# A change to a kernel

A Trainium2 kernel in raw Bass. Each change is traced through the code before it is run; then its result is given, and at the end why.

## The inputs

From the reference program:

~~~python
kernel_name = 'mk_perceiver_d1_seqx_r2_0fbcc1'
~~~

The reference program's inputs, by name, type and shape:

~~~text
x: float32 [1, 256, 512]
ctx_1024: float32 [1, 25088, 512]
L0_xattn_Wk: float32 [512, 512]
L0_xattn_Wv: float32 [512, 512]
L0_xattn_bv: float32 [512]
L0_xattn_Wq: float32 [512, 512]
L0_xattn_bq: float32 [512]
L0_xattn_Wo: float32 [512, 512]
L0_xattn_bo: float32 [512]
L0_attn_W1: float32 [512, 512]
L0_attn_W2: float32 [512, 512]
L0_attn_bias: float32 [512]
L0_attn_embeddings_table: float32 [21, 512]
L0_ffn_router_w: float32 [8, 512]
L0_ffn_expert_bias: float32 [8]
L0_ffn_w1: float32 [8, 1024, 512]
L0_ffn_w3: float32 [8, 1024, 512]
L0_ffn_w2: float32 [8, 512, 1024]
L0_ffn_sw1: float32 [2, 1024, 512]
L0_ffn_sw3: float32 [2, 1024, 512]
L0_ffn_sw2: float32 [2, 512, 1024]
~~~

## The kernel

This version passes the check below. Parts that the changes do not touch are left out, as marked.

~~~python
from contextlib import ExitStack
import math
import concourse.bass as bass
from concourse import mybir
P = 128
F32 = mybir.dt.float32
F16 = mybir.dt.float16
U32 = mybir.dt.uint32
ALU = mybir.AluOpType
ACT = mybir.ActivationFunctionType
AX = mybir.AxisListType
D = 512
DC = D // P
TOK = 256
TB = TOK // P
KEYS = 25088
KT = 7
GK = KT * P
NG = KEYS // GK
HALF = GK // 2
PAIRS = 4
TAPS = 21
NE = 8
NS = 2
NX = NS + NE
ND = NS + 3
NC = NX - ND
HID = 1024
HB = HID // P
HH = HID // 2
PIECE = 2048
PIECES = 3 * 4096 // PIECE
RAW = 3
SC = 1.0 / math.sqrt(D)
LN_P = 12 * math.log(2.0)
WSC = 64.0
EPS = 1e-5
def need(eng, sem, count):
    if not (isinstance(count, int) and count <= 0):
        eng.wait_ge(sem, count)
def perceiver_kernel(nc, x, ctx_nat, ctx_t, wmats, bq, bv, bo, bias, table, router, ebias, wexp, out):
    with ExitStack() as keep:
        def sb(name, shape, dt, stack=keep):
            return stack.enter_context(nc.sbuf_tensor(name, shape, dt))
        def sem(name):
            return keep.enter_context(nc.semaphore(name))
        ident = sb("ident", [P, P], F32)
        x_sb = sb("x_sb", [P, TB, D], F32)
        x1 = sb("x1", [P, TB, D], F32)
        acc = sb("acc", [P, TB, D], F32)
        bo_b = sb("bo_b", [P, D], F32)
        bias_b = sb("bias_b", [P, D], F32)
        ebias_b = sb("ebias_b", [P, NE], F32)
        bq_sb = sb("bq_sb", [P, DC], F32)
        bv_sb = sb("bv_sb", [P, DC], F32)
        table_sb = sb("table_sb", [P, DC, TAPS], F32)
        router_sb = sb("router_sb", [P, DC, NE], F32)
        stats = sb("stats", [P, TB, 6], F32)
        mv = sb("mv", [P, TB, 2], F32)
        var_e = sb("var_e", [P, TB], F32)
        std = sb("std", [P, TB], F32)
        rstd = sb("rstd", [P, TB], F32)
# ... lines 63 to 69 left out
        rden = sb("rden", [P, TB], F32)
# ... lines 71 to 94 left out
        wts = sb("wts", [P, 4, DC, D], F32, old)
# ... lines 96 to 100 left out
        xgh = sb("xgh", [P, DC, P], F16)
        xgl = sb("xgl", [P, DC, P], F16)
# ... lines 103 to 110 left out
        att = ExitStack()
# ... lines 112 to 119 left out
        pTl = sb("pTl", [P, KT, TOK], F16, att)
        qTh = sb("qTh", [P, DC, TOK], F16, att)
        qTl = sb("qTl", [P, DC, TOK], F16, att)
        att.close()
        wraw = sb("wraw", [P, RAW, PIECE], F32)
        wh = sb("wh", [P, 2, PIECES, PIECE], F16)
        wl = sb("wl", [P, 2, PIECES, PIECE], F16)
        t1 = sb("t1", [P, DC, TOK], F32)
        t2 = sb("t2", [P, DC, TOK], F32)
        xpad = sb("xpad", [P, DC, TAPS - 1 + TOK], F32)
        macc = sb("macc", [P, TB, D], F32)
        xTh = sb("xTh", [P, DC, TOK], F16)
        xTl = sb("xTl", [P, DC, TOK], F16)
        sil = sb("sil", [P, 2, TOK], F32)
        hf = sb("hf", [P, 2, TOK], F32)
        hh = sb("hh", [P, 4, TOK], F16)
        hl = sb("hl", [P, 4, TOK], F16)
        xn = prob[:, :, 0:D]
        xnT = rawN[:, 1, 0:2, :].rearrange("p a (b t) -> p (a b) t", t=TOK)
        qpT = rawN[:, 1, 2:4, :].rearrange("p a (b t) -> p (a b) t", t=TOK)
        ps = keep.enter_context(nc.psum_tensor("ps", [P, 8, 512], F32))
        psS = ps[:, 0:4, :]
        psT = ps[:, 4:6, :]
        psO = ps[:, 6:8, :]
        def cols(bank):
            return ps[:, bank:bank + 2, :].rearrange("p a (b t) -> p (a b) t", t=TOK)
        def w13(t, par, m):
# ... lines 147 to 149 left out
        s_x = sem("s_x")
        s_wqk = sem("s_wqk")
        s_small = sem("s_small")
# ... lines 153 to 156 left out
        s_ident = sem("s_ident")
        s_iota = sem("s_iota")
        s_init = sem("s_init")
        s_ln = sem("s_ln")
        s_std = sem("s_std")
        s_pe = sem("s_pe")
        s_ev = sem("s_ev")
        s_qh = sem("s_qh")
        s_ql = sem("s_ql")
        s_hiT = sem("s_hiT")
        s_loT = sem("s_loT")
# ... lines 168 to 178 left out
        s_PV = sem("s_PV")
        s_acc = sem("s_acc")
        s_den = sem("s_den")
        s_mid = sem("s_mid")
        s_zt = sem("s_zt")
        s_zero = sem("s_zero")
        s_gap = sem("s_gap")
# ... lines 186 to 196 left out
        s_xg = sem("s_xg")
        s_xgh = sem("s_xgh")
        s_xgl = sem("s_xgl")
# ... lines 200 to 211 left out
        s_wlo = sem("s_wlo")
# ... lines 213 to 221 left out
        PAIR_TILES = [(0, 2), (2, 4), (4, 6), (6, 7)]
# ... lines 223 to 225 left out
        def _(sp):
# ... lines 227 to 234 left out
            def load_t(g, slot):
                sp.dma_start(rawT[:, slot], ctx_t[g]).then_inc(s_rawT[slot], 16)
            def load_n(g, slot):
                sp.dma_start(rawN[:, slot], ctx_nat[g]).then_inc(s_rawN[slot], 16)
            def split_t(count):
                sp.wait_ge(s_hiT, 4 * count)
                sp.wait_ge(s_loT, 4 * count)
            def split_n(count):
                sp.wait_ge(s_hiN, 4 * count)
                sp.wait_ge(s_loN, 4 * count)
            load_t(0, 0)
            load_n(0, 0)
            load_t(1, 1)
            split_t(1)
            load_t(2, 0)
            sp.wait_ge(s_qh, 1)
            sp.wait_ge(s_ql, 1)
            load_n(1, 1)
            split_t(2)
            load_t(3, 1)
            split_n(1)
            load_n(2, 0)
            for m in range(2):
                sp.dma_start(wts[:, m], wmats[2 + m]).then_inc(s_wvo, 16)
            for m in range(2):
                sp.dma_start(wts[:, 2 + m], wmats[4 + m]).then_inc(s_w12, 16)
# ... lines 261 to 293 left out
        def _(pool):
            nc.gpsimd.memset(ident[:], 0.0).then_inc(s_ident, 1)
            pool.wait_ge(s_ident, 1)
            nc.gpsimd.affine_select(out=ident[:], in_=ident[:], compare_op=ALU.not_equal, fill=1.0, base=0,
                                    pattern=[[-1, P]], channel_multiplier=1).then_inc(s_ident, 1)
            nc.gpsimd.iota(iota8[:], pattern=[[1, NE]], base=0, channel_multiplier=0,
                           allow_small_or_imprecise_dtypes=True).then_inc(s_iota, 1)
            nc.gpsimd.memset(comb[:, :, 0:NS], 1.0 / (WSC * WSC)).then_inc(s_iota, 1)
            nc.gpsimd.iota(iota_s[:], pattern=[[1, P]], base=0, channel_multiplier=0,
                           allow_small_or_imprecise_dtypes=True).then_inc(s_iota, 1)
            nc.gpsimd.memset(ones16[:], 1.0).then_inc(s_iota, 1)
            pool.wait_ge(s_iota, 4)
            nc.gpsimd.affine_select(out=before16[:], in_=ones16[:], compare_op=ALU.is_gt, fill=0.0, base=0,
                                    pattern=[[1, P]], channel_multiplier=-1).then_inc(s_iota, 1)
            pool.wait_ge(s_ident, 2)
            nc.gpsimd.tensor_copy(ident16[:], ident[:]).then_inc(s_iota, 1)
        @block.scalar
        def _(act):
            def root(n):
                act.wait_ge(s_ln, 6 * n + 4)
                nc.scalar.activation(std[:], var_e[:], ACT.Sqrt).then_inc(s_std, 1)
            def hi_t(g, par, c):
                nc.scalar.activation(cTh[:, par, c], rawT[:, par, c], ACT.Copy).then_inc(s_hiT, 1)
            def hi_n(par, j):
                a, b = PAIR_TILES[j]
                nc.scalar.activation(cNh[:, par, a:b], rawN[:, par, a:b], ACT.Copy).then_inc(s_hiN, 1)
            def landed(sems, g, par):
                act.wait_ge(sems[par], (g - par) * 8 + 16)
            def softmax(n, par):
                act.wait_ge(s_ref, 2 * n + 2)
# ... lines 324 to 330 left out
            def prob_hi(g, j):
                a, b = PAIR_TILES[j]
                act.wait_ge(s_T, PAIRS * g + j + 1)
                nc.scalar.activation(pTh[:, a:b], psT[:, j % 2, 0:(b - a) * TOK].rearrange("p (a t) -> p a t", t=TOK),
                                     ACT.Copy).then_inc(s_pth, 1)
            root(0)
            landed(s_rawT, 0, 0)
            for c in range(DC):
                hi_t(0, 0, c)
            act.wait_ge(s_pe, 3)
            nc.scalar.activation(qTh[:], cols(4), ACT.Copy).then_inc(s_qh, 1)
            landed(s_rawN, 0, 0)
            for j in range(PAIRS):
                hi_n(0, j)
# ... lines 345 to 348 left out
            def step(g, par, more_t=True, more=True):
                need(act, s_PV, 2 * g)
                for j in (0, 1):
                    prob_hi(g, j)
                if more_t:
                    landed(s_rawT, g + 2, par)
                    act.wait_ge(s_S, 2 * g + 2)
                    for c in range(DC):
                        hi_t(g + 2, par, c)
                for j in (2, 3):
                    prob_hi(g, j)
                if more:
                    landed(s_rawN, g + 1, 1 - par)
                    for j in (0, 1):
                        hi_n(1 - par, j)
                    softmax(g + 1, 1 - par)
                    for j in (2, 3):
                        hi_n(1 - par, j)
# ... lines 367 to 372 left out
            step(NG - 1, 1, more_t=False, more=False)
            def split_hi(e, par, k):
                act.wait_ge(s_wraw[k % RAW], 32 * e + 16 * (k // RAW) + 16)
                nc.scalar.activation(wh[:, par, k], wraw[:, k % RAW], ACT.Copy, scale=WSC).then_inc(s_whi, 1)
            act.wait_ge(s_PV, 2 * NG)
            for k in range(4):
                split_hi(0, 0, k)
            act.wait_ge(s_pe, 5)
            for c in range(DC):
                nc.scalar.activation(t2[:, c], cols(2)[:, c], ACT.Identity, bias=bv_sb[:, c:c + 1]).then_inc(s_zt, 1)
            root(1)
            for k in range(4, PIECES):
                split_hi(0, 0, k)
            root(2)
            act.wait_ge(s_pe, 10)
            nc.scalar.activation(xTh[:], cols(0), ACT.Copy).then_inc(s_qh, 1)
            def silu(i, slot):
                act.wait_ge(s_H, i + 1)
                need(act, s_h, i - 1)
                nc.scalar.activation(sil[:, slot % 2], ps[:, slot, 0:TOK], ACT.Silu, scale=1.0 / WSC).then_inc(s_sil, 1)
            def hidden_hi(i, slot):
                act.wait_ge(s_h, i + 1)
                need(act, s_h2, i - 3)
                nc.scalar.activation(hh[:, slot], hf[:, slot % 2], ACT.Copy).then_inc(s_hh, 1)
            def expert(e, par):
                for b in range(HB):
                    i = HB * e + b
                    silu(i, b % 4)
                    if (e, b) == (0, 0):
                        act.wait_ge(s_gap, 1)
                        nc.scalar.activation(pr[:, :, 1:2], pr[:, :, 0:1], ACT.Exp).then_inc(s_gexp, 1)
                    if (e, b) == (0, 1):
                        nc.scalar.activation(xnh[:], acc[:], ACT.Copy).then_inc(s_xnh, 1)
                    if b >= 2:
                        if b == 2:
                            need(act, s_h2, HB * e)
                        split_hi(e + 1, 1 - par, b - 2)
                    hidden_hi(i, b % 4)
            for e in range(ND):
                expert(e, e % 2)
            def gathered_hi(r, bank):
                act.wait_ge(s_xg, r + 1)
                nc.scalar.activation(xgh[:], ps[:, bank, :].rearrange("p (c t) -> p c t", t=P), ACT.Copy)\
                    .then_inc(s_xgh, 1)
            def gathered(r):
                e, par = ND + r, (ND + r) % 2
                def half(h):
                    act.wait_ge(s_c1, 2 * r + h + 1)
                    need(act, s_cp, 2 * (r - 1) + h + 1)
                    nc.scalar.activation(csil[:, h], ps[:, 2 * h, :], ACT.Silu, scale=1.0 / WSC).then_inc(s_csil, 1)
                def hidden(h):
                    act.wait_ge(s_cT, 2 * r + h + 1)
                    nc.scalar.activation(chh[:, 4 * h:4 * h + 4], ps[:, 4 + h, :].rearrange("p (c t) -> p c t", t=P),
                                         ACT.Copy).then_inc(s_chh, 1)
                def split(k):
                    if r < NC - 1:
                        split_hi(e + 1, 1 - par, k)
                if r == 0:
                    act.wait_ge(s_h2, HB * ND)
                else:
                    act.wait_ge(s_cY, r)
                split(0)
                split(1)
                half(0)
                split(2)
                hidden(0)
                split(3)
                half(1)
                split(4)
                hidden(1)
                if r < NC - 1:
                    gathered_hi(r + 1, 4)
                split(5)
                act.wait_ge(s_cY, r + 1)
                nc.scalar.activation(yh[:], ps[:, 6, :], ACT.Copy, scale=1.0 / WSC).then_inc(s_yh, 1)
            gathered_hi(0, 6)
            for r in range(NC):
                gathered(r)
        @block.vector
        def _(dve):
            V = nc.vector
            def norm(n, src, dst):
                for b in range(TB):
                    V.bn_stats(stats[:, b], src[:, b]).then_inc(s_ln, 1)
                dve.wait_ge(s_ln, 6 * n + 2)
                for b in range(TB):
                    last = V.bn_aggr(mv[:, b], stats[:, b])
                last.then_inc(s_ln, 1)
                dve.wait_ge(s_ln, 6 * n + 3)
                V.tensor_scalar(var_e[:], mv[:, :, 1], EPS, None, ALU.add).then_inc(s_ln, 1)
                dve.wait_ge(s_std, n + 1)
                V.reciprocal(rstd[:], std[:]).then_inc(s_ln, 1)
                dve.wait_ge(s_ln, 6 * n + 5)
                for b in range(TB):
                    last = V.tensor_scalar(dst[:, b], src[:, b], mv[:, b, 0:1], rstd[:, b:b + 1],
                                           ALU.subtract, ALU.mult)
                last.then_inc(s_ln, 1)
            def lo_t(g, par, c):
                dve.wait_ge(s_hiT, 4 * g + c + 1)
                V.tensor_tensor(cTl[:, par, c], rawT[:, par, c], cTh[:, par, c], ALU.subtract).then_inc(s_loT, 1)
            def lo_n(g, par, j):
                a, b = PAIR_TILES[j]
                dve.wait_ge(s_hiN, 4 * g + j + 1)
                V.tensor_tensor(cNl[:, par, a:b], rawN[:, par, a:b], cNh[:, par, a:b], ALU.subtract).then_inc(s_loN, 1)
            def reference_max(n, par):
                for b in range(TB):
# ... lines 479 to 490 left out
            def accumulate(g, par):
# ... lines 492 to 497 left out
                for b in range(TB):
                    dve.wait_ge(s_PV, 2 * g + b + 1)
                    V.scalar_tensor_tensor(acc[:, b], acc[:, b], alpha[:, par, b:b + 1], psO[:, b],
                                           ALU.mult, ALU.add).then_inc(s_acc, 1)
            V.memset(mx[:], -1e30).then_inc(s_init, 1)
            V.memset(den[:], 0.0).then_inc(s_init, 1)
            V.memset(acc[:], 0.0).then_inc(s_init, 1)
            dve.wait_ge(s_x, 16)
            norm(0, x_sb, xn)
            dve.wait_ge(s_pe, 1)
            V.tensor_copy(xnT, cols(4)).then_inc(s_ev, 1)
            dve.wait_ge(s_pe, 2)
            dve.wait_ge(s_small, 16 * 7)
            for c in range(DC):
                last = V.tensor_scalar(qpT[:, c], cols(6)[:, c], bq_sb[:, c:c + 1], None, ALU.add)
            last.then_inc(s_ev, 1)
            for c in range(DC):
                lo_t(0, 0, c)
            for b in range(TB):
                last = V.tensor_tensor(x1[:, b], x_sb[:, b], bo_b[:], ALU.add)
            last.then_inc(s_init, 1)
            dve.wait_ge(s_qh, 1)
            V.tensor_tensor(qTl[:], cols(4), qTh[:], ALU.subtract).then_inc(s_ql, 1)
            for j in range(PAIRS):
                lo_n(0, 0, j)
            dve.wait_ge(s_init, 3)
            reference_max(0, 0)
            for c in range(DC):
                lo_t(1, 1, c)
            def step(g, par, more_t=True, more=True):
                for j in (0, 1):
                    prob_lo(g, j)
                if more_t:
                    for c in (0, 1, 2):
                        lo_t(g + 2, par, c)
                for j in (2, 3):
                    prob_lo(g, j)
                if more_t:
                    lo_t(g + 2, par, 3)
                if more:
                    reference_max(g + 1, 1 - par)
                    for j in range(PAIRS):
                        lo_n(g + 1, 1 - par, j)
                accumulate(g, par)
# ... lines 542 to 547 left out
            step(NG - 1, 1, more_t=False, more=False)
            def split_lo(e, par, k):
                dve.wait_ge(s_whi, PIECES * e + k + 1)
                V.scalar_tensor_tensor(wl[:, par, k], wraw[:, k % RAW], WSC, wh[:, par, k],
                                       ALU.mult, ALU.subtract).then_inc(s_wlo, 1)
            steps = [0]
            def done(ins):
                steps[0] += 1
                ins.then_inc(s_mid, 1)
                dve.wait_ge(s_mid, steps[0])
            dve.wait_ge(s_den, 2 * NG)
            done(V.reciprocal(rden[:], den[:]))
            dve.wait_ge(s_acc, 2 * NG)
            for b in range(TB):
                last = V.tensor_scalar(acc[:, b], acc[:, b], rden[:, b:b + 1], None, ALU.mult)
            last.then_inc(s_ev, 1)
            done(V.memset(xpad[:, :, 0:TAPS - 1], 0.0))
            dve.wait_ge(s_pe, 4)
            V.tensor_copy(t1[:], cols(0)).then_inc(s_ev, 1)
            for k in range(4):
                split_lo(0, 0, k)
            dve.wait_ge(s_pe, 6)
            done(V.tensor_tensor(x1[:], x1[:], ps[:, 4:6, :], ALU.add))
            norm(1, x1, acc)
            dve.wait_ge(s_pe, 7)
            V.tensor_copy(xpad[:, :, TAPS - 1:], cols(0)).then_inc(s_ev, 1)
            dve.wait_ge(s_ev, 5)
            for j in range(1, TAPS):
                for c in range(DC):
                    src = xpad[:, c, TAPS - 1 - j:TAPS - 1 - j + TOK]
                    tap = table_sb[:, c, j:j + 1]
                    if j == 1:
                        last = V.tensor_scalar(t1[:, c], src, tap, None, ALU.mult)
                    else:
                        dve.wait_ge(s_zero, DC * (j - 2) + c + 1)
                        last = V.scalar_tensor_tensor(t1[:, c], src, tap, t1[:, c], ALU.mult, ALU.add)
                    last.then_inc(s_zero, 1)
            for b in range(TB):
                last = V.tensor_tensor(x1[:, b], x1[:, b], bias_b[:], ALU.add)
            done(last)
            for k in range(4, PIECES):
                split_lo(0, 0, k)
            dve.wait_ge(s_pe, 9)
            done(V.tensor_tensor(macc[:], x1[:], ps[:, 2:4, :], ALU.add))
            norm(2, macc, acc)
            dve.wait_ge(s_qh, 2)
            V.tensor_tensor(xTl[:], cols(0), xTh[:], ALU.subtract).then_inc(s_ql, 1)
            V.tensor_copy(t2[:], cols(0)).then_inc(s_ev, 1)
            def route_top():
                dve.wait_ge(s_pe, 11)
                for b in range(TB):
                    last = V.tensor_tensor(logits[:, b], ps[:, 6, NE * b:NE * b + NE], ebias_b[:], ALU.add)
                done(last)
# ... lines 601 to 651 left out
            def route_places_t():
                dve.wait_ge(s_placeT, 1)
                V.tensor_copy(placeT[:, 0:4], ps[:, 6, :].bitcast(F16).rearrange("p (r t) -> p r t", t=TOK))\
                    .then_inc(s_placed, 1)
                V.tensor_copy(placeT[:, 4], ps[:, 7, 0:TOK // 2].bitcast(F16)).then_inc(s_placed, 1)
            def rows_lo():
                dve.wait_ge(s_xnh, 1)
                V.tensor_tensor(xnl[:], acc[:], xnh[:], ALU.subtract).then_inc(s_xnl, 1)
            routing = {(0, 0): route_top, (0, 1): route_weights, (0, 2): rows_lo, (0, 5): route_order,
                       (0, 6): route_mine, (1, 4): route_places, (2, 4): route_places_t}
            def product(i, slot):
                dve.wait_ge(s_sil, i + 1)
# ... lines 664 to 683 left out
            def expert(e, par):
                for b in range(HB):
                    i = HB * e + b
                    if e > 0 and b == 2:
                        combine(e - 1)
                    product(i, b % 4)
                    if (e, b) in routing:
                        routing[e, b]()
                    if b >= 2:
                        split_lo(e + 1, 1 - par, b - 2)
                    hidden_lo(i, b % 4)
            for e in range(ND):
                expert(e, e % 2)
            def gathered_lo(r, bank):
                dve.wait_ge(s_xg, r + 1)
                V.tensor_copy(xgl[:], ps[:, bank, :].rearrange("p (c t) -> p c t", t=P)).then_inc(s_xgl, 1)
            def gathered(r):
                e, par = ND + r, (ND + r) % 2
                def half(h):
                    dve.wait_ge(s_csil, 2 * r + h + 1)
                    need(dve, s_cT, 2 * (r - 1) + h + 1)
                    V.tensor_tensor(ch[:, h], csil[:, h], ps[:, 2 * h + 1, :], ALU.mult).then_inc(s_cp, 1)
                def hidden(h):
                    dve.wait_ge(s_chh, 2 * r + h + 1)
                    V.tensor_tensor(chl[:, 4 * h:4 * h + 4], ps[:, 4 + h, :].rearrange("p (c t) -> p c t", t=P),
                                    chh[:, 4 * h:4 * h + 4], ALU.subtract).then_inc(s_chl, 1)
                def split(k):
                    if r < NC - 1:
                        split_lo(e + 1, 1 - par, k)
                if r == 0:
                    combine(ND - 1)
                split(0)
                split(1)
                half(0)
                if r > 0:
                    combine(e - 1)
                split(2)
                hidden(0)
                split(3)
                half(1)
                split(4)
                hidden(1)
                if r < NC - 1:
                    gathered_lo(r + 1, 7)
                split(5)
                dve.wait_ge(s_yh, r + 1)
                V.scalar_tensor_tensor(yl[:], ps[:, 6, :], 1.0 / WSC, yh[:], ALU.mult, ALU.subtract).then_inc(s_yl, 1)
            gathered_lo(0, 7)
            for r in range(NC):
                gathered(r)
            combine(NX - 1)
        @block.tensor
        def _(pe):
            mm = nc.tensor.matmul
            def transpose_rows(bank, src):
                for c in range(DC):
                    for b in range(TB):
                        last = nc.tensor.transpose(cols(bank)[:, c, b * P:(b + 1) * P], src[:, b, c * P:(c + 1) * P],
                                                   ident[:])
                last.then_inc(s_pe, 1)
            def project_t(bank, w, src):
                for o in range(DC):
                    for c in range(DC):
                        last = mm(cols(bank)[:, o], wts[:, w, c, o * P:(o + 1) * P], src[:, c],
                                  start=(c == 0), stop=(c == DC - 1))
                last.then_inc(s_pe, 1)
            def project(bank, w, src, first=True, final=True):
                for b in range(TB):
                    for c in range(DC):
                        last = mm(ps[:, bank + b, :], src(c, b), wts[:, w, c, :],
                                  start=(first and c == 0), stop=(final and c == DC - 1))
                last.then_inc(s_pe, 1)
            def scores(n, par, b):
                for c in range(DC):
                    for q, k in ((qTh, cTh), (qTh, cTl), (qTl, cTh)):
# ... lines 759 to 768 left out
                                                   prob[:, q, t * P:(t + 1) * P], ident[:])
                last.then_inc(s_T, 1)
            pe.wait_ge(s_ident, 2)
            pe.wait_ge(s_ln, 6)
            transpose_rows(4, xn)
            pe.wait_ge(s_ev, 1)
            pe.wait_ge(s_wqk, 32)
            project_t(6, 0, xnT)
            pe.wait_ge(s_ev, 2)
            project_t(4, 1, qpT)
            pe.wait_ge(s_qh, 1)
            pe.wait_ge(s_ql, 1)
            pe.wait_ge(s_hiT, 4)
            pe.wait_ge(s_loT, 4)
            for b in range(TB):
                scores(0, 0, b)
            def step(g, par, more=True):
                pe.wait_ge(s_exp, 2 * g + 2)
                need(pe, s_ptl, PAIRS * g)
# ... lines 788 to 814 left out
            step(NG - 3, 1)
            step(NG - 2, 0)
            step(NG - 1, 1, more=False)
            pe.wait_ge(s_ev, 3)
            transpose_rows(0, acc)
            pe.wait_ge(s_ev, 4)
            pe.wait_ge(s_wvo, 32)
            project_t(2, 0, t1)
            pe.wait_ge(s_zt, DC)
            project(4, 1, lambda c, b: t2[:, c, b * P:(b + 1) * P])
            pe.wait_ge(s_ln, 12)
            transpose_rows(0, acc)
            pe.wait_ge(s_ev, 5)
            pe.wait_ge(s_w12, 32)
            for b in range(TB):
                for c in range(DC):
                    last = mm(ps[:, 2 + b, :], xpad[:, c, TAPS - 1 + b * P:TAPS - 1 + (b + 1) * P], wts[:, 2, c, :],
                              start=(c == 0), stop=False)
            last.then_inc(s_pe, 1)
            for c in range(DC):
                pe.wait_ge(s_zero, DC * (TAPS - 2) + c + 1)
                for b in range(TB):
                    last = mm(ps[:, 2 + b, :], t1[:, c, b * P:(b + 1) * P], wts[:, 3, c, :],
                              start=False, stop=(c == DC - 1))
            last.then_inc(s_pe, 1)
            pe.wait_ge(s_ln, 18)
            transpose_rows(0, acc)
            pe.wait_ge(s_ev, 6)
            for b in range(TB):
                for c in range(DC):
                    last = mm(ps[:, 6, NE * b:NE * b + NE], t2[:, c, b * P:(b + 1) * P], router_sb[:, c],
                              start=(c == 0), stop=(c == DC - 1))
            last.then_inc(s_pe, 1)
            pe.wait_ge(s_qh, 2)
            pe.wait_ge(s_ql, 2)
            def first(e, par, b):
                i = HB * e + b
                if b == 0:
                    pe.wait_ge(s_whi, PIECES * e + 4)
                    pe.wait_ge(s_wlo, PIECES * e + 4)
                need(pe, s_h, i - 3)
                for m in range(2):
                    for c in range(DC):
                        for w, xt in ((wh, xTh), (wh, xTl), (wl, xTh)):
                            last = mm(ps[:, b % 4, m * TOK:(m + 1) * TOK], w13(w, par, m)[:, c, b * P:(b + 1) * P],
                                      xt[:, c], start=(c == 0 and w is wh and xt is xTh),
                                      stop=(c == DC - 1 and w is wl))
                last.then_inc(s_H, 1)
# ... lines 863 to 908 left out
            def expert(e, par):
                for b in range(2, HB + 2):
                    if b < HB:
                        first(e, par, b)
                    elif e < ND - 1:
                        first(e + 1, 1 - par, b - HB)
                    if (e, b) in routing:
                        routing[e, b]()
                    second(e, par, b - 2)
# ... lines 918 to 969 left out
                    gather(r + 1, 4, 7)
                output(1).then_inc(s_cY, 1)
            first(0, 0, 0)
            first(0, 0, 1)
            for e in range(ND):
                expert(e, e % 2)
            for r in range(NC):
                gathered(r)
            scatter(NC - 1)
def kernel(**inputs):
# ... lines 980 to 1007 left out
    args, ins = [], {}
    for name, v in arrays.items():
        ins[f"{name}_dram"] = np.ascontiguousarray(v)
        args.append(nc.dram_tensor(f"{name}_dram", v.shape, mybir.dt.from_np(v.dtype), kind="ExternalInput").ap())
    args.append(nc.dram_tensor("out_dram", a["x"].shape, F32, kind="ExternalOutput").ap())
# ... lines 1013 to 1016 left out
~~~

## The check

Each version is built for the chip and then run in the instruction-level simulator with its race detector on. The run must end, and the outputs must be finite and agree with the reference within bounds. A version can fail by a data race, a semaphore race, a deadlock, NaN or inf, wrong values, a read of memory that it has not written, or a refusal by the build. The simulator fills memory that was never written with NaN and refuses most reads of bytes that still belong to an earlier tile. The race detector takes semaphore waits and drains, with what follows from them, as order. Queue order serves between TensorE's matmuls and transposes, except in the row-tile case below; on another engine it does not order a compute instruction's write after an earlier compute instruction's read, whatever the distance. It also counts as data races, when nothing orders them, two engines on one PSUM bank and 32-partition quadrant, reads included; two matmuls from different row tiles of one tiling mode into one bank and quadrant; and two Pool instructions in which different Q7 cores both read or both write the same 16 partitions, the cores being counted from each operand's start partition. A wait on an engine's compute instruction covers its earlier compute instructions. Most reads of SBUF or PSUM bytes last written under another tensor's name are refused, padding included.

## Change 1, to the kernel above

~~~diff
--- before.py
+++ after.py
@@ -20,6 +20,7 @@
 HALF = GK // 2
 PAIRS = 4
 TAPS = 21
+PE_TAPS = [(3, j) for j in range(1, TAPS)] + [(2, j) for j in range(TAPS - 5, TAPS)]
 NE = 8
 NS = 2
 NX = NS + NE
@@ -120,10 +121,10 @@
         pTl = sb("pTl", [P, KT, TOK], F16, att)
         qTh = sb("qTh", [P, DC, TOK], F16, att)
         qTl = sb("qTl", [P, DC, TOK], F16, att)
+        diag = sb("diag", [P, len(PE_TAPS), P], F32, att)
         att.close()
         wraw = sb("wraw", [P, RAW, PIECE], F32)
         wh = sb("wh", [P, 2, PIECES, PIECE], F16)
-        wl = sb("wl", [P, 2, PIECES, PIECE], F16)
         t1 = sb("t1", [P, DC, TOK], F32)
         t2 = sb("t2", [P, DC, TOK], F32)
         xpad = sb("xpad", [P, DC, TAPS - 1 + TOK], F32)
@@ -134,6 +135,7 @@
         hf = sb("hf", [P, 2, TOK], F32)
         hh = sb("hh", [P, 4, TOK], F16)
         hl = sb("hl", [P, 4, TOK], F16)
+        wl = sb("wl", [P, 2, PIECES, PIECE], F16)
         xn = prob[:, :, 0:D]
         xnT = rawN[:, 1, 0:2, :].rearrange("p a (b t) -> p (a b) t", t=TOK)
         qpT = rawN[:, 1, 2:4, :].rearrange("p a (b t) -> p (a b) t", t=TOK)
@@ -157,10 +159,17 @@
         s_ident = sem("s_ident")
         s_iota = sem("s_iota")
         s_init = sem("s_init")
-        s_ln = sem("s_ln")
+        s_dve = sem("s_dve")
+        s_var = sem("s_var")
         s_std = sem("s_std")
+        s_norm = sem("s_norm")
         s_pe = sem("s_pe")
         s_ev = sem("s_ev")
+        s_eva = sem("s_eva")
+        s_res = sem("s_res")
+        s_diag = sem("s_diag")
+        s_xh = sem("s_xh")
+        s_xl = sem("s_xl")
         s_qh = sem("s_qh")
         s_ql = sem("s_ql")
         s_hiT = sem("s_hiT")
@@ -179,7 +188,6 @@
         s_PV = sem("s_PV")
         s_acc = sem("s_acc")
         s_den = sem("s_den")
-        s_mid = sem("s_mid")
         s_zt = sem("s_zt")
         s_zero = sem("s_zero")
         s_gap = sem("s_gap")
@@ -247,8 +255,8 @@
             load_t(1, 1)
             split_t(1)
             load_t(2, 0)
-            sp.wait_ge(s_qh, 1)
-            sp.wait_ge(s_ql, 1)
+            sp.wait_ge(s_qh, 2)
+            sp.wait_ge(s_ql, 2)
             load_n(1, 1)
             split_t(2)
             load_t(3, 1)
@@ -307,11 +315,22 @@
                                     pattern=[[1, P]], channel_multiplier=-1).then_inc(s_iota, 1)
             pool.wait_ge(s_ident, 2)
             nc.gpsimd.tensor_copy(ident16[:], ident[:]).then_inc(s_iota, 1)
+            pool.wait_ge(s_x, 16)
+            pool.wait_ge(s_small, 16 * 7)
+            for b in range(TB):
+                nc.gpsimd.tensor_tensor(x1[:, b], x_sb[:, b], bo_b[:], ALU.add).then_inc(s_res, 1)
+            for n, (c, j) in enumerate(PE_TAPS):
+                nc.gpsimd.tensor_scalar(diag[:, n], ident[:], table_sb[:, c, j:j + 1], None, ALU.mult)\
+                    .then_inc(s_diag, 1)
+            for b in range(TB):
+                pool.wait_ge(s_norm, 2 * TB)
+                nc.gpsimd.tensor_tensor(x1[:, b], x1[:, b], bias_b[:], ALU.add).then_inc(s_res, 1)
         @block.scalar
         def _(act):
-            def root(n):
-                act.wait_ge(s_ln, 6 * n + 4)
-                nc.scalar.activation(std[:], var_e[:], ACT.Sqrt).then_inc(s_std, 1)
+            def root(m):
+                act.wait_ge(s_var, m + 1)
+                nc.scalar.activation(std[:, m % TB:m % TB + 1], var_e[:, m % TB:m % TB + 1], ACT.Sqrt)\
+                    .then_inc(s_std, 1)
             def hi_t(g, par, c):
                 nc.scalar.activation(cTh[:, par, c], rawT[:, par, c], ACT.Copy).then_inc(s_hiT, 1)
             def hi_n(par, j):
@@ -334,11 +353,20 @@
                 nc.scalar.activation(pTh[:, a:b], psT[:, j % 2, 0:(b - a) * TOK].rearrange("p (a t) -> p a t", t=TOK),
                                      ACT.Copy).then_inc(s_pth, 1)
             root(0)
+            root(1)
+            act.wait_ge(s_pe, 2)
+            nc.scalar.activation(xnT[:, 2:4], cols(4)[:, 2:4], ACT.Copy).then_inc(s_eva, 1)
             landed(s_rawT, 0, 0)
             for c in range(DC):
                 hi_t(0, 0, c)
-            act.wait_ge(s_pe, 3)
-            nc.scalar.activation(qTh[:], cols(4), ACT.Copy).then_inc(s_qh, 1)
+            act.wait_ge(s_small, 16 * 7)
+            act.wait_ge(s_pe, 4)
+            for c in (2, 3):
+                last = nc.scalar.activation(qpT[:, c], cols(6)[:, c], ACT.Identity, bias=bq_sb[:, c:c + 1])
+            last.then_inc(s_eva, 1)
+            for h in range(2):
+                act.wait_ge(s_pe, 5 + h)
+                nc.scalar.activation(qTh[:, 2 * h:2 * h + 2], cols(4)[:, 2 * h:2 * h + 2], ACT.Copy).then_inc(s_qh, 1)
             landed(s_rawN, 0, 0)
             for j in range(PAIRS):
                 hi_n(0, j)
@@ -375,17 +403,28 @@
                 act.wait_ge(s_wraw[k % RAW], 32 * e + 16 * (k // RAW) + 16)
                 nc.scalar.activation(wh[:, par, k], wraw[:, k % RAW], ACT.Copy, scale=WSC).then_inc(s_whi, 1)
             act.wait_ge(s_PV, 2 * NG)
-            for k in range(4):
-                split_hi(0, 0, k)
-            act.wait_ge(s_pe, 5)
+            split_hi(0, 0, 0)
+            act.wait_ge(s_pe, 8)
+            nc.scalar.activation(t1[:, 2:4], cols(0)[:, 2:4], ACT.Copy).then_inc(s_eva, 1)
+            split_hi(0, 0, 1)
+            split_hi(0, 0, 2)
             for c in range(DC):
+                act.wait_ge(s_pe, 9 + c // 2)
                 nc.scalar.activation(t2[:, c], cols(2)[:, c], ACT.Identity, bias=bv_sb[:, c:c + 1]).then_inc(s_zt, 1)
-            root(1)
-            for k in range(4, PIECES):
-                split_hi(0, 0, k)
+            split_hi(0, 0, 3)
             root(2)
-            act.wait_ge(s_pe, 10)
-            nc.scalar.activation(xTh[:], cols(0), ACT.Copy).then_inc(s_qh, 1)
+            split_hi(0, 0, 4)
+            root(3)
+            act.wait_ge(s_pe, 14)
+            nc.scalar.activation(xpad[:, 2:4, TAPS - 1:], cols(0)[:, 2:4], ACT.Copy).then_inc(s_eva, 1)
+            split_hi(0, 0, 5)
+            act.wait_ge(s_pe, 15)
+            nc.scalar.activation(t1[:, 3], ps[:, 6, 0:TOK], ACT.Copy).then_inc(s_eva, 1)
+            root(4)
+            root(5)
+            for h in range(2):
+                act.wait_ge(s_pe, 19 + h)
+                nc.scalar.activation(xTh[:, 2 * h:2 * h + 2], cols(0)[:, 2 * h:2 * h + 2], ACT.Copy).then_inc(s_xh, 1)
             def silu(i, slot):
                 act.wait_ge(s_H, i + 1)
                 need(act, s_h, i - 1)
@@ -398,10 +437,10 @@
                 for b in range(HB):
                     i = HB * e + b
                     silu(i, b % 4)
-                    if (e, b) == (0, 0):
+                    if (e, b) == (0, 1):
                         act.wait_ge(s_gap, 1)
                         nc.scalar.activation(pr[:, :, 1:2], pr[:, :, 0:1], ACT.Exp).then_inc(s_gexp, 1)
-                    if (e, b) == (0, 1):
+                    if (e, b) == (0, 2):
                         nc.scalar.activation(xnh[:], acc[:], ACT.Copy).then_inc(s_xnh, 1)
                     if b >= 2:
                         if b == 2:
@@ -410,10 +449,12 @@
                     hidden_hi(i, b % 4)
             for e in range(ND):
                 expert(e, e % 2)
-            def gathered_hi(r, bank):
+            def gathered_rows(r, bank_h, bank_l):
                 act.wait_ge(s_xg, r + 1)
-                nc.scalar.activation(xgh[:], ps[:, bank, :].rearrange("p (c t) -> p c t", t=P), ACT.Copy)\
+                nc.scalar.activation(xgh[:], ps[:, bank_h, :].rearrange("p (c t) -> p c t", t=P), ACT.Copy)\
                     .then_inc(s_xgh, 1)
+                nc.scalar.activation(xgl[:], ps[:, bank_l, :].rearrange("p (c t) -> p c t", t=P), ACT.Copy)\
+                    .then_inc(s_xgl, 1)
             def gathered(r):
                 e, par = ND + r, (ND + r) % 2
                 def half(h):
@@ -441,32 +482,37 @@
                 split(4)
                 hidden(1)
                 if r < NC - 1:
-                    gathered_hi(r + 1, 4)
+                    gathered_rows(r + 1, 4, 7)
                 split(5)
                 act.wait_ge(s_cY, r + 1)
                 nc.scalar.activation(yh[:], ps[:, 6, :], ACT.Copy, scale=1.0 / WSC).then_inc(s_yh, 1)
-            gathered_hi(0, 6)
+            gathered_rows(0, 6, 7)
             for r in range(NC):
                 gathered(r)
         @block.vector
         def _(dve):
             V = nc.vector
-            def norm(n, src, dst):
-                for b in range(TB):
-                    V.bn_stats(stats[:, b], src[:, b]).then_inc(s_ln, 1)
-                dve.wait_ge(s_ln, 6 * n + 2)
-                for b in range(TB):
+            steps = [0]
+            def done(ins):
+                steps[0] += 1
+                ins.then_inc(s_dve, 1)
+                dve.wait_ge(s_dve, steps[0])
+            def norm(m, blocks, src, dst):
+                for b in blocks:
+                    last = V.bn_stats(stats[:, b], src[:, b])
+                done(last)
+                for b in blocks:
                     last = V.bn_aggr(mv[:, b], stats[:, b])
-                last.then_inc(s_ln, 1)
-                dve.wait_ge(s_ln, 6 * n + 3)
-                V.tensor_scalar(var_e[:], mv[:, :, 1], EPS, None, ALU.add).then_inc(s_ln, 1)
-                dve.wait_ge(s_std, n + 1)
-                V.reciprocal(rstd[:], std[:]).then_inc(s_ln, 1)
-                dve.wait_ge(s_ln, 6 * n + 5)
-                for b in range(TB):
-                    last = V.tensor_scalar(dst[:, b], src[:, b], mv[:, b, 0:1], rstd[:, b:b + 1],
-                                           ALU.subtract, ALU.mult)
-                last.then_inc(s_ln, 1)
+                done(last)
+                for b in blocks:
+                    V.tensor_scalar(var_e[:, b:b + 1], mv[:, b, 1:2], EPS, None, ALU.add).then_inc(s_var, 1)
+                dve.wait_ge(s_std, m + len(blocks))
+                for b in blocks:
+                    last = V.reciprocal(rstd[:, b:b + 1], std[:, b:b + 1])
+                done(last)
+                for b in blocks:
+                    V.tensor_scalar(dst[:, b], src[:, b], mv[:, b, 0:1], rstd[:, b:b + 1],
+                                    ALU.subtract, ALU.mult).then_inc(s_norm, 1)
             def lo_t(g, par, c):
                 dve.wait_ge(s_hiT, 4 * g + c + 1)
                 V.tensor_tensor(cTl[:, par, c], rawT[:, par, c], cTh[:, par, c], ALU.subtract).then_inc(s_loT, 1)
@@ -503,21 +549,20 @@
             V.memset(den[:], 0.0).then_inc(s_init, 1)
             V.memset(acc[:], 0.0).then_inc(s_init, 1)
             dve.wait_ge(s_x, 16)
-            norm(0, x_sb, xn)
+            norm(0, (0, 1), x_sb, xn)
             dve.wait_ge(s_pe, 1)
-            V.tensor_copy(xnT, cols(4)).then_inc(s_ev, 1)
-            dve.wait_ge(s_pe, 2)
+            V.tensor_copy(xnT[:, 0:2], cols(4)[:, 0:2]).then_inc(s_ev, 1)
             dve.wait_ge(s_small, 16 * 7)
-            for c in range(DC):
+            dve.wait_ge(s_pe, 3)
+            for c in (0, 1):
                 last = V.tensor_scalar(qpT[:, c], cols(6)[:, c], bq_sb[:, c:c + 1], None, ALU.add)
             last.then_inc(s_ev, 1)
             for c in range(DC):
                 lo_t(0, 0, c)
-            for b in range(TB):
-                last = V.tensor_tensor(x1[:, b], x_sb[:, b], bo_b[:], ALU.add)
-            last.then_inc(s_init, 1)
-            dve.wait_ge(s_qh, 1)
-            V.tensor_tensor(qTl[:], cols(4), qTh[:], ALU.subtract).then_inc(s_ql, 1)
+            for h in range(2):
+                dve.wait_ge(s_qh, h + 1)
+                V.tensor_tensor(qTl[:, 2 * h:2 * h + 2], cols(4)[:, 2 * h:2 * h + 2], qTh[:, 2 * h:2 * h + 2],
+                                ALU.subtract).then_inc(s_ql, 1)
             for j in range(PAIRS):
                 lo_n(0, 0, j)
             dve.wait_ge(s_init, 3)
@@ -550,51 +595,57 @@
                 dve.wait_ge(s_whi, PIECES * e + k + 1)
                 V.scalar_tensor_tensor(wl[:, par, k], wraw[:, k % RAW], WSC, wh[:, par, k],
                                        ALU.mult, ALU.subtract).then_inc(s_wlo, 1)
-            steps = [0]
-            def done(ins):
-                steps[0] += 1
-                ins.then_inc(s_mid, 1)
-                dve.wait_ge(s_mid, steps[0])
             dve.wait_ge(s_den, 2 * NG)
             done(V.reciprocal(rden[:], den[:]))
             dve.wait_ge(s_acc, 2 * NG)
             for b in range(TB):
-                last = V.tensor_scalar(acc[:, b], acc[:, b], rden[:, b:b + 1], None, ALU.mult)
-            last.then_inc(s_ev, 1)
-            done(V.memset(xpad[:, :, 0:TAPS - 1], 0.0))
-            dve.wait_ge(s_pe, 4)
-            V.tensor_copy(t1[:], cols(0)).then_inc(s_ev, 1)
+                V.tensor_scalar(acc[:, b], acc[:, b], rden[:, b:b + 1], None, ALU.mult).then_inc(s_ev, 1)
+            V.memset(xpad[:, :, 0:TAPS - 1], 0.0).then_inc(s_zero, 1)
+            dve.wait_ge(s_pe, 7)
+            V.tensor_copy(t1[:, 0:2], cols(0)[:, 0:2]).then_inc(s_ev, 1)
             for k in range(4):
                 split_lo(0, 0, k)
-            dve.wait_ge(s_pe, 6)
-            done(V.tensor_tensor(x1[:], x1[:], ps[:, 4:6, :], ALU.add))
-            norm(1, x1, acc)
-            dve.wait_ge(s_pe, 7)
-            V.tensor_copy(xpad[:, :, TAPS - 1:], cols(0)).then_inc(s_ev, 1)
-            dve.wait_ge(s_ev, 5)
-            for j in range(1, TAPS):
-                for c in range(DC):
-                    src = xpad[:, c, TAPS - 1 - j:TAPS - 1 - j + TOK]
-                    tap = table_sb[:, c, j:j + 1]
-                    if j == 1:
-                        last = V.tensor_scalar(t1[:, c], src, tap, None, ALU.mult)
-                    else:
-                        dve.wait_ge(s_zero, DC * (j - 2) + c + 1)
-                        last = V.scalar_tensor_tensor(t1[:, c], src, tap, t1[:, c], ALU.mult, ALU.add)
-                    last.then_inc(s_zero, 1)
+            dve.wait_ge(s_res, TB)
             for b in range(TB):
-                last = V.tensor_tensor(x1[:, b], x1[:, b], bias_b[:], ALU.add)
-            done(last)
-            for k in range(4, PIECES):
-                split_lo(0, 0, k)
-            dve.wait_ge(s_pe, 9)
-            done(V.tensor_tensor(macc[:], x1[:], ps[:, 2:4, :], ALU.add))
-            norm(2, macc, acc)
-            dve.wait_ge(s_qh, 2)
-            V.tensor_tensor(xTl[:], cols(0), xTh[:], ALU.subtract).then_inc(s_ql, 1)
+                dve.wait_ge(s_pe, 11 + b)
+                done(V.tensor_tensor(x1[:, b], x1[:, b], ps[:, 4 + b, :], ALU.add))
+                norm(TB + b, (b,), x1, acc)
+                if b == 0:
+                    split_lo(0, 0, 4)
+            dve.wait_ge(s_pe, 13)
+            V.tensor_copy(xpad[:, 0:2, TAPS - 1:], cols(0)[:, 0:2]).then_inc(s_ev, 1)
+            dve.wait_ge(s_ev, 6)
+            dve.wait_ge(s_eva, 4)
+            dve.wait_ge(s_zero, 1)
+            order_dve = [(c, j) for j in range(1, TAPS) for c in (0, 1)]
+            order_dve += [(2, j) for j in range(1, TAPS) if (2, j) not in PE_TAPS]
+            step_of = {}
+            for n, (c, j) in enumerate(order_dve):
+                src = xpad[:, c, TAPS - 1 - j:TAPS - 1 - j + TOK]
+                tap = table_sb[:, c, j:j + 1]
+                if j == 1:
+                    last = V.tensor_scalar(t1[:, c], src, tap, None, ALU.mult)
+                else:
+                    dve.wait_ge(s_zero, step_of[c])
+                    last = V.scalar_tensor_tensor(t1[:, c], src, tap, t1[:, c], ALU.mult, ALU.add)
+                last.then_inc(s_zero, 1)
+                step_of[c] = n + 2
+            dve.wait_ge(s_pe, 16)
+            dve.wait_ge(s_zero, step_of[2])
+            V.tensor_tensor(t1[:, 2], t1[:, 2], ps[:, 7, 0:TOK], ALU.add).then_inc(s_zero, 1)
+            dve.wait_ge(s_res, 2 * TB)
+            for b in range(TB):
+                dve.wait_ge(s_pe, 17 + b)
+                done(V.tensor_tensor(macc[:, b], x1[:, b], ps[:, 2 + b, :], ALU.add))
+                norm(2 * TB + b, (b,), macc, acc)
+            for h in range(2):
+                dve.wait_ge(s_xh, h + 1)
+                V.tensor_tensor(xTl[:, 2 * h:2 * h + 2], cols(0)[:, 2 * h:2 * h + 2], xTh[:, 2 * h:2 * h + 2],
+                                ALU.subtract).then_inc(s_xl, 1)
             V.tensor_copy(t2[:], cols(0)).then_inc(s_ev, 1)
+            split_lo(0, 0, 5)
             def route_top():
-                dve.wait_ge(s_pe, 11)
+                dve.wait_ge(s_pe, 21)
                 for b in range(TB):
                     last = V.tensor_tensor(logits[:, b], ps[:, 6, NE * b:NE * b + NE], ebias_b[:], ALU.add)
                 done(last)
@@ -657,7 +708,7 @@
             def rows_lo():
                 dve.wait_ge(s_xnh, 1)
                 V.tensor_tensor(xnl[:], acc[:], xnh[:], ALU.subtract).then_inc(s_xnl, 1)
-            routing = {(0, 0): route_top, (0, 1): route_weights, (0, 2): rows_lo, (0, 5): route_order,
+            routing = {(0, 1): route_top, (0, 2): route_weights, (0, 3): rows_lo, (0, 5): route_order,
                        (0, 6): route_mine, (1, 4): route_places, (2, 4): route_places_t}
             def product(i, slot):
                 dve.wait_ge(s_sil, i + 1)
@@ -694,9 +745,6 @@
                     hidden_lo(i, b % 4)
             for e in range(ND):
                 expert(e, e % 2)
-            def gathered_lo(r, bank):
-                dve.wait_ge(s_xg, r + 1)
-                V.tensor_copy(xgl[:], ps[:, bank, :].rearrange("p (c t) -> p c t", t=P)).then_inc(s_xgl, 1)
             def gathered(r):
                 e, par = ND + r, (ND + r) % 2
                 def half(h):
@@ -723,36 +771,30 @@
                 half(1)
                 split(4)
                 hidden(1)
-                if r < NC - 1:
-                    gathered_lo(r + 1, 7)
                 split(5)
                 dve.wait_ge(s_yh, r + 1)
                 V.scalar_tensor_tensor(yl[:], ps[:, 6, :], 1.0 / WSC, yh[:], ALU.mult, ALU.subtract).then_inc(s_yl, 1)
-            gathered_lo(0, 7)
             for r in range(NC):
                 gathered(r)
             combine(NX - 1)
         @block.tensor
         def _(pe):
             mm = nc.tensor.matmul
-            def transpose_rows(bank, src):
-                for c in range(DC):
-                    for b in range(TB):
+            def transpose_rows(bank, src, sem, count):
+                for b in range(TB):
+                    pe.wait_ge(sem, count + b + 1)
+                    for c in range(DC):
                         last = nc.tensor.transpose(cols(bank)[:, c, b * P:(b + 1) * P], src[:, b, c * P:(c + 1) * P],
                                                    ident[:])
-                last.then_inc(s_pe, 1)
+                        if b == TB - 1 and c % 2 == 1:
+                            last.then_inc(s_pe, 1)
             def project_t(bank, w, src):
                 for o in range(DC):
                     for c in range(DC):
                         last = mm(cols(bank)[:, o], wts[:, w, c, o * P:(o + 1) * P], src[:, c],
                                   start=(c == 0), stop=(c == DC - 1))
-                last.then_inc(s_pe, 1)
-            def project(bank, w, src, first=True, final=True):
-                for b in range(TB):
-                    for c in range(DC):
-                        last = mm(ps[:, bank + b, :], src(c, b), wts[:, w, c, :],
-                                  start=(first and c == 0), stop=(final and c == DC - 1))
-                last.then_inc(s_pe, 1)
+                    if o % 2 == 1:
+                        last.then_inc(s_pe, 1)
             def scores(n, par, b):
                 for c in range(DC):
                     for q, k in ((qTh, cTh), (qTh, cTl), (qTl, cTh)):
@@ -769,15 +811,16 @@
                                                    prob[:, q, t * P:(t + 1) * P], ident[:])
                 last.then_inc(s_T, 1)
             pe.wait_ge(s_ident, 2)
-            pe.wait_ge(s_ln, 6)
-            transpose_rows(4, xn)
+            transpose_rows(4, xn, s_norm, 0)
             pe.wait_ge(s_ev, 1)
+            pe.wait_ge(s_eva, 1)
             pe.wait_ge(s_wqk, 32)
             project_t(6, 0, xnT)
             pe.wait_ge(s_ev, 2)
+            pe.wait_ge(s_eva, 2)
             project_t(4, 1, qpT)
-            pe.wait_ge(s_qh, 1)
-            pe.wait_ge(s_ql, 1)
+            pe.wait_ge(s_qh, 2)
+            pe.wait_ge(s_ql, 2)
             pe.wait_ge(s_hiT, 4)
             pe.wait_ge(s_loT, 4)
             for b in range(TB):
@@ -815,38 +858,56 @@
             step(NG - 3, 1)
             step(NG - 2, 0)
             step(NG - 1, 1, more=False)
-            pe.wait_ge(s_ev, 3)
-            transpose_rows(0, acc)
-            pe.wait_ge(s_ev, 4)
+            transpose_rows(0, acc, s_ev, 2)
+            pe.wait_ge(s_ev, 5)
+            pe.wait_ge(s_eva, 3)
             pe.wait_ge(s_wvo, 32)
             project_t(2, 0, t1)
             pe.wait_ge(s_zt, DC)
-            project(4, 1, lambda c, b: t2[:, c, b * P:(b + 1) * P])
-            pe.wait_ge(s_ln, 12)
-            transpose_rows(0, acc)
-            pe.wait_ge(s_ev, 5)
+            for b in range(TB):
+                for c in range(DC):
+                    last = mm(ps[:, 4 + b, :], t2[:, c, b * P:(b + 1) * P], wts[:, 1, c, :],
+                              start=(c == 0), stop=(c == DC - 1))
+                last.then_inc(s_pe, 1)
+            transpose_rows(0, acc, s_norm, TB)
+            pe.wait_ge(s_ev, 6)
+            pe.wait_ge(s_eva, 4)
             pe.wait_ge(s_w12, 32)
             for b in range(TB):
                 for c in range(DC):
-                    last = mm(ps[:, 2 + b, :], xpad[:, c, TAPS - 1 + b * P:TAPS - 1 + (b + 1) * P], wts[:, 2, c, :],
-                              start=(c == 0), stop=False)
-            last.then_inc(s_pe, 1)
-            for c in range(DC):
-                pe.wait_ge(s_zero, DC * (TAPS - 2) + c + 1)
-                for b in range(TB):
-                    last = mm(ps[:, 2 + b, :], t1[:, c, b * P:(b + 1) * P], wts[:, 3, c, :],
-                              start=False, stop=(c == DC - 1))
-            last.then_inc(s_pe, 1)
-            pe.wait_ge(s_ln, 18)
-            transpose_rows(0, acc)
-            pe.wait_ge(s_ev, 6)
+                    mm(ps[:, 2 + b, :], xpad[:, c, TAPS - 1 + b * P:TAPS - 1 + (b + 1) * P], wts[:, 2, c, :],
+                       start=(c == 0), stop=False)
+            pe.wait_ge(s_diag, len(PE_TAPS))
+            pe.wait_ge(s_zero, 1)
+            for n, (c, j) in enumerate(PE_TAPS):
+                bank = 6 if c == 3 else 7
+                final = n + 1 == len(PE_TAPS) or PE_TAPS[n + 1][0] != c
+                last = mm(ps[:, bank, 0:TOK], diag[:, n], xpad[:, c, TAPS - 1 - j:TAPS - 1 - j + TOK],
+                          start=(n == 0 or PE_TAPS[n - 1][0] != c), stop=final)
+                if final:
+                    last.then_inc(s_pe, 1)
+            def memory(b, c, stop=False):
+                return mm(ps[:, 2 + b, :], t1[:, c, b * P:(b + 1) * P], wts[:, 3, c, :], start=False, stop=stop)
+            pe.wait_ge(s_zero, 1 + 2 * (TAPS - 1))
             for b in range(TB):
-                for c in range(DC):
-                    last = mm(ps[:, 6, NE * b:NE * b + NE], t2[:, c, b * P:(b + 1) * P], router_sb[:, c],
-                              start=(c == 0), stop=(c == DC - 1))
-            last.then_inc(s_pe, 1)
-            pe.wait_ge(s_qh, 2)
-            pe.wait_ge(s_ql, 2)
+                memory(b, 0)
+                memory(b, 1)
+            pe.wait_ge(s_eva, 5)
+            memory(0, 3)
+            memory(1, 3)
+            pe.wait_ge(s_zero, 1 + 2 * (TAPS - 1) + TAPS - 1 - 5 + 1)
+            for b in range(TB):
+                memory(b, 2, True).then_inc(s_pe, 1)
+            transpose_rows(0, acc, s_norm, 2 * TB)
+            pe.wait_ge(s_xh, 2)
+            pe.wait_ge(s_xl, 2)
+            def router_logits():
+                pe.wait_ge(s_ev, 7)
+                for b in range(TB):
+                    for c in range(DC):
+                        last = mm(ps[:, 6, NE * b:NE * b + NE], t2[:, c, b * P:(b + 1) * P], router_sb[:, c],
+                                  start=(c == 0), stop=(c == DC - 1))
+                last.then_inc(s_pe, 1)
             def first(e, par, b):
                 i = HB * e + b
                 if b == 0:
@@ -970,6 +1031,7 @@
                     gather(r + 1, 4, 7)
                 output(1).then_inc(s_cY, 1)
             first(0, 0, 0)
+            router_logits()
             first(0, 0, 1)
             for e in range(ND):
                 expert(e, e % 2)
~~~

### Trace

**Step 1. Inventory.**
- `PE_TAPS`: 20 pairs (3, j) and 5 pairs (2, 16..20), 25 in all.
- `diag` [128, 25, 128] F32 joins `att`; `wl` moves to the end.
- Semaphores: `s_ln`, `s_mid` go; `s_dve`, `s_var`, `s_norm`, `s_eva`, `s_res`, `s_diag`, `s_xh`, `s_xl` come.
- SP waits for `s_qh`, `s_ql` 2.
- Pool: x1 residual, diag, x1 bias.
- ACT: roots per block; half copies of xnT, qpT, qTh, t1, xpad, xTh; t1[3] from bank 6; routing slots shift; xgl moves here.
- DVE: block norms, half copies, a shorter tap chain, t2 copy, `split_lo` 5.
- PE: `s_pe` per half, diag matmuls in banks 6 and 7, a split memory product, `router_logits` after `first(0, 0, 0)`.

**Step 2. Does diag survive until PE reads it?** diag is 25·128·4 = 12800 B. Eight `att` lines are left out. Names and indexing suggest rawT, rawN (28672 each), four f16 splits (14336 each), prob 7168 and pTh 3584. With pTl 3584 and qTh/qTl 4096, that puts diag at about 133120–145920. After close: wraw 24576, wh 49152, t1 4096, t2 4096, xpad 4416, macc 4096, xTh/xTl 4096, sil/hf 4096, hh/hl 4096, sum 102720. `wl[:, 0]` then ends at 127296 and `wl[:, 1]` at 151872. diag would lie in `wl[:, 1]`, first written by `split_lo(1, 1, 0)`, after DVE's `wait_ge(s_pe, 16)`. The peak would stay at 151872. This rests on inferred shapes but shows no conflict.

**Step 3. Pool operands.** x_sb and the tables are awaited by `s_x` 16 and `s_small` 112, ident by `s_ident` 2. All operands are SBUF and start at partition 0, so each core keeps its own partitions. The bias add waits for `s_norm` 4, which covers DVE's x1 writes and norm reads. DVE waits for `s_res` 2, later 4; only Pool increments it.

**Step 4. First projections.** `transpose_rows(4, ...)` raises `s_pe` to 1 after block 1, columns 0 and 1. Column c is in bank 4 + c//2, so DVE reads bank 4 while PE writes 5; ACT takes bank 5 at 2. `project_t(6)` gives 3 and 4, read in banks 6 and 7. `project_t(4)` waits for `s_ev` 2, `s_eva` 2 and gives 5 and 6. For qTl, half 0 is DVE on bank 4 while ACT is on bank 5. SP refills rawN slot 1 after `s_ql` 2, behind the last qpT read. Disjoint.

**Step 5. Norm counts.** Norm 0: `s_var` 2, `s_std` wait 0 + 2, `s_norm` 2. Norms 2 and 3: `s_std` 3 and 4, `s_norm` 3 and 4. Norms 4 and 5: 5 and 6. Does rstd[:, 0] get rewritten while the earlier norm reads it? `s_norm` 4 leads to PE's transposes and `s_pe` 13, which DVE awaits before norm 4. The `done` waits cover each read after write. That closes it.

**Step 6. Middle section, deadlock or bank clash?** acc gives `s_ev` 3 and 4; transposes give `s_pe` 7 and 8; DVE and ACT copy t1 halves (`s_ev` 5, `s_eva` 3); `project_t(2)` gives 9 and 10; ACT t2 reads bank 2 at 9 and bank 3 at 10. Output matmuls give 11 and 12, so DVE reads bank 4 while PE writes 5. ACT runs split 3, root(2), split 4, root(3); DVE runs splits 0–3, norm 2, `split_lo` 4, norm 3. Each has its producer ahead. Transposes give 13 and 14, xpad `s_ev` 6 and `s_eva` 4. The wraw load lines are left out; no wait on them can be checked.

**Step 7. Taps.** The memset makes `s_zero` 1. `order_dve` has 40 entries for c = 0, 1 and 15 for c = 2. Entry n leaves `s_zero` at n + 2, matching `step_of`. First entry 2, fortieth 41, last 56, bank 7 add 57. PE waits for 41, then 1 + 40 + 20 − 5 + 1 = 57. Diagonal matmuls compute tap[p]·xpad[p, t]; c = 3 ends bank 6 with `s_pe` 15, c = 2 bank 7 with 16. Groups open in banks 2 and 3 are not cleared, since the Trainium skill's PSUM page limits a first-matmul clear on trn2 to the output's own bank. Memory products end with 17 and 18; DVE reads bank 2 while PE writes 3. Values agree with the old chain.

**Step 8. Third transpose and what follows.** PE writes banks 0 and 1, `s_pe` 19 and 20. ACT writes xTh halves, `s_xh` 1 and 2. DVE subtracts, `s_xl` 1 and 2, then issues `V.tensor_copy(t2[:], cols(0)).then_inc(s_ev, 1)`, making `s_ev` 7. That copy reads banks 0 and 1.

Does PE wait for it before reusing bank 0? PE does `pe.wait_ge(s_xh, 2)`, `pe.wait_ge(s_xl, 2)`; the function `router_logits` is only defined there, with `pe.wait_ge(s_ev, 7)` inside. The calls are `first(0, 0, 0)` and only then `router_logits()`. In `first(0, 0, 0)` the output is `ps[:, b % 4, ...]`, bank 0, both 256-column halves.

**Step 9. Can another wait close it?** `first` waits for `s_whi` 4 and `s_wlo` 4. The fourth `split_lo` ran before `s_pe` 11 was awaited, and `split_lo` 4 inside the b == 0 norm; both precede the t2 copy. Only `split_lo(0, 0, 5)` follows it, and that is count 6. `need(pe, s_h, -3)` emits nothing. `s_xl` 2 is raised by the subtraction ahead of the copy; a wait covers earlier instructions, not a later one. `s_norm` 6 is earlier still. The old code awaited `s_ev` 6, the t2 copy, before the router matmuls and so before `first`.

So the DVE read of bank 0 and the PE write of bank 0, all quadrants, are unordered. The Trainium skill's PSUM page says a TensorE write against a VectorE read in one bank and quadrant is a collision that the hardware does not arbitrate. In time they also meet: the copy starts as the subtraction ends, which is when PE is released.

**Step 10. Remaining places.** `router_logits` writes bank 6 after `s_eva` 5, so ACT's t1[3] read is past. `s_gap` moves to slot (0, 1) on ACT beside DVE's route_top; `s_pe` 21 comes after `first(0, 0, 0)`, with no cycle in the printed lines. xgh and xgl are both on ACT, in banks 4 and 7 or 6 and 7, gated by `s_xg`; the rest of the gathering is left out.

**Step 11. Forecast.** The one fault found is the t2 copy from banks 0 and 1 against `first(0, 0, 0)` in bank 0. No wait orders them on any schedule, so the race detector should report it before possible wrong router values count. The diag overlay is a lesser uncertainty.

Verdict before the run: it fails with a data race (chance of passing: 4 in 100).

### Result

The version failed with a data race.

~~~text
PsumBankConflict: PSUM bank conflict (core 0): PE WRITE(ps) and the earlier DVE READ(ps) both use PSUM bank 0, partitions 0-31, and nothing orders them: the earlier instruction is DVE instruction #700 and engine PE is only synchronized with DVE instructions through #699.
Prior Instruction I-1517 : DVE TensorCopy out=[dt.float32@t2_set:[[1024, 128], [1, 1024]]] in=[dt.float32@ps_set:[[4096, 128], [1, 1024]]]  update:S[s_ev]++1
Current Instruction I-2956 :  PE Matmult wait:S[s_wlo]>=4 out=[dt.float32@ps_set:[[4096, 128], [1, 256]]] in=[dt.float16@xTh_set:[[1024, 128], [1, 256]], dt.float16@wh_set:[[24576, 128], [1, 128]]] start_tensor_calc=True stop_tensor_calc=False tile_size=(128, 128) tile_position=(0, 0) 
~~~

## Trying a fix

Steps 8 and 9 found this fault: DVE #700, I-1517, is the `t2` copy raising `s_ev`; I-2956 is the first matmul of `first(0, 0, 0)`, synchronized only through #699. PE needs `s_ev` 7 before that call; hoisting the wait leaves `router_logits()` in its new place.

~~~diff
--- before.py
+++ after.py
@@ -902,6 +902,6 @@
             pe.wait_ge(s_xh, 2)
             pe.wait_ge(s_xl, 2)
+            pe.wait_ge(s_ev, 7)
             def router_logits():
-                pe.wait_ge(s_ev, 7)
                 for b in range(TB):
                     for c in range(DC):
~~~

`s_ev` 7 is raised by the `t2` copy, so its reads of banks 0 and 1 end before either `first` call writes them, and the router matmuls still see `t2` written. The copy depends only on transposes and `s_xh`, already issued, so no cycle arises. The remaining risk is a later fault in left-out expert or gathering lines, after the shifted routing slots and the move of `xgl` to ACT. Chance of passing: 84 in 100.

The patched version passed the check.

The run confirms the cause and shows no later failure in the simulator; the patched version was not run on a chip. The hoisted `pe.wait_ge(s_ev, 7)` cures the fault and keeps `router_logits()` after `first(0, 0, 0)`. Placing the copy between the `s_xh` 2 wait and the second `xTl` subtraction would put it under `s_xl` 2; that was not run.

## Why change 1 failed

The deciding rule is that two engines on one PSUM bank and quadrant need an order, a reader and a writer included; it is in the check and on the Trainium skill's PSUM page. Before the change `pe.wait_ge(s_ev, 6)` stood ahead of the router matmuls, and so ahead of `first(0, 0, 0)`. By that page an overlap on a chip raises a collision error, and the colliding read mostly returns wrong data. On a chip. Not run.

The trace in hindsight. The forecast was right, for the real cause. Steps 8 and 9 decided it, and they hold. Recounted: `s_zero` ends at 57, `s_ev` at 7 with the copy, and `diag` takes 12800 B. Step 2 rested on inferred shapes of left-out `att` tensors; steps 6 and 10 left the wraw loads and the gathering open. The pass of the patched version shows no checker complaint there, but the failing message itself settles none of these. The trace named no second fault, and the run showed none.

To carry over. When a consumer's wait is moved behind other work on its queue, list every PSUM bank and quadrant that the overtaking work touches and check that a remaining wait reaches every other engine's last earlier access there, read or write, not merely the instruction before it.
